# A change to a kernel

A Trainium2 kernel in Tile for eight cores. Each change is traced through the code before it is run; then its result is given, and at the end why.

## The inputs

From the reference program:

~~~python
kernel_name = 'mk_prb_d1_jaxref_r8_2254c7'
~~~

The reference program's inputs, by name, type and shape, before any split over the cores:

~~~text
L0_attn_x: bfloat16 [2, 1024, 512]
L0_attn_wq_a: bfloat16 [192, 512]
L0_attn_q_norm_w: bfloat16 [192]
L0_attn_wq_b: bfloat16 [6144, 192]
L0_attn_wkv_a: bfloat16 [128, 512]
L0_attn_kv_norm_w: bfloat16 [64]
L0_attn_wkv_b: bfloat16 [8192, 64]
L0_attn_wo: bfloat16 [512, 4096]
L0_ffn_w12: bfloat16 [1024, 512]
L0_ffn_b12: bfloat16 [1024]
L0_ffn_w3: bfloat16 [512, 512]
L0_ffn_b3: bfloat16 [512]
~~~

## The kernel

This version passes the check below.

~~~python
from collections import deque
import numpy as np
import ml_dtypes
import concourse.bass as bass
from concourse import mybir
BF = mybir.dt.bfloat16
F16 = mybir.dt.float16
F32 = mybir.dt.float32
AF = mybir.ActivationFunctionType
ALU = mybir.AluOpType
ET = mybir.EngineType
G8 = [list(range(8))]
C8 = ("core_a", "core_b", "hbm")
def input_shard_spec():
    return {
        "L0_attn_x": ("core_a", None, None),
        "L0_attn_wq_b": (C8, None),
        "L0_attn_wkv_b": (C8, None),
        "L0_attn_wo": (None, C8),
        "L0_ffn_w12": (C8, None),
        "L0_ffn_w3": (C8, None),
    }
def _tables():
    bf = ml_dtypes.bfloat16
    ident = np.eye(128, dtype=np.float32)
    perm = np.zeros((128, 128), np.float32)
    for hh in range(2):
        for i in range(32):
            for two in range(2):
                perm[hh * 64 + 2 * i + two, hh * 64 + two * 32 + i] = 1
    const = np.concatenate([ident, perm], axis=1).astype(bf)
    freqs = (1.0 / 10000.0 ** (np.arange(0, 64, 2, dtype=np.float32) / np.float32(64))).astype(np.float32)
    tabk = np.zeros((4, 128, 128), np.float32)
    tabq = np.zeros((4, 128, 512), np.float32)
    mask = np.zeros((4, 128, 128), np.float32)
    p = np.arange(128)
    for j in range(4):
        tok = 4 * np.arange(256) + j
        ang = (tok[None, :].astype(np.float32) * freqs[p % 32][:, None]).astype(np.float32)
        sign = np.where((p % 64) < 32, 1.0, -1.0)[:, None]
        tabq[j, :, 0:256] = np.cos(ang)
        tabq[j, :, 256:512] = np.sin(ang) * sign
        for i in range(2):
            t = (512 * i + 4 * p + j)[:, None].astype(np.float32)
            a = (t * freqs[None, :]).astype(np.float32)
            tabk[j, :, 32 * i:32 * i + 32] = np.cos(a)
            tabk[j, :, 64 + 32 * i:96 + 32 * i] = np.sin(a)
        key = 4 * (p % 32) + p // 32
        ok = (key[:, None] <= (4 * np.arange(32) + j)[None, :]).astype(np.float32)
        mask[j] = np.tile(ok, (1, 4))
    return const, tabk, tabq.astype(np.float16), mask.astype(bf)
def kernel(tc, ins, outs):
    nc = tc.nc
    out = outs[0]
    x = ins["L0_attn_x"]
    const_np, tabk_np, tabq_np, mask_np = _tables()
    const_d = nc.inline_tensor(const_np, name="const_tab")
    tabk_d = nc.inline_tensor(tabk_np, name="ropek_tab")
    tabq_d = nc.inline_tensor(tabq_np, name="ropeq_tab")
    mask_d = nc.inline_tensor(mask_np, name="mask_tab")
    with (
        tc.sbuf_pool(name="sb", bufs=1) as sb,
        tc.sbuf_pool(name="wk", bufs=2) as wk,
        tc.sbuf_pool(name="pt", bufs=6) as pt,
        tc.psum_pool(name="ps", bufs=1) as ps,
    ):
        def S_tile(shape, dt, name):
            return ps.tile(shape, dt, tag="S", bufs=3, name=name)
        def M_tile(shape, dt, name):
            return ps.tile(shape, dt, tag="M", bufs=2, name=name)
        W1all = sb.tile([96, 2, 8, 512], BF, name="W1all")
        kall = sb.tile([128, 8, 256], BF, name="kall")
        fall = sb.tile([128, 8, 768], BF, name="fall")
        oall = sb.tile([128, 2, 8, 512], BF, name="oall")
        og = sb.tile([128, 2, 8, 512], BF, name="og")
        def row(ap):
            return ap.rearrange("j p f -> p (j f)")
        cst = sb.tile([128, 256], BF, name="cst")
        wqn = sb.tile([128, 4, 192], BF, name="wqn")
        wkvb = sb.tile([128, 8, 64], BF, name="wkvb")
        wqp = sb.tile([128, 2, 192], BF, name="wqp")
        wkva = sb.tile([128, 512], BF, name="wkva")
        wqa = sb.tile([96, 2, 512], BF, name="wqa")
        w12 = sb.tile([128, 512], BF, name="w12")
        w3 = sb.tile([64, 512], BF, name="w3")
        xq = sb.tile([128, 2, 512], BF, name="xq")
        tabk = sb.tile([128, 128], F32, name="tabk")
        tabq = sb.tile([128, 512], F16, name="tabq")
        mask = sb.tile([128, 128], BF, name="mask")
        wo = sb.tile([128, 4, 512], BF, name="wo")
        kvw = sb.tile([128, 64], BF, name="kvw")
        b3 = sb.tile([128, 512], BF, name="b3")
        qnw_b = sb.tile([96, 2], BF, name="qnw_b")
        b12_b = sb.tile([128, 8], BF, name="b12_b")
        wqb = ins["L0_attn_wq_b"].rearrange("(h d) k -> d h k", h=4)
        man = tc.manual_schedule(engines={ET.PE, ET.Activation, ET.DVE, ET.Pool, ET.SP})
        col = tc.collective(replica_groups=G8, shared_outs=[W1all[:], kall[:], fall[:], oall[:], og[:]], sems=8, stream="w")
        ident, perm_p = cst[:, 0:128], cst[:, 128:256]
        mhalf = sb.tile([128, 4], F32, name="mhalf")
        Cv = sb.tile([128, 8, 65], BF, name="Cv")
        def rstd_of(dst, var, eps, mul, n):
            t = wk.tile([128, n], F32, tag="rs_t", name="rs_t")
            nc.vector.tensor_scalar(out=t[:], in0=var, scalar1=mul, scalar2=eps, op0=ALU.mult, op1=ALU.add)
            nc.gpsimd.tensor_tensor(out=dst, in0=t[:], in1=mhalf[:, 0:n], op=ALU.pow)
        with man, col as cc:
            j_sp = nc.sync.partition_id() % 4
            b_dve = nc.vector.partition_id() // 4
            nc.gpsimd.memset(mhalf[:], -0.5)
            nc.gpsimd.memset(Cv[:, :, 64:65], 1.0)
            xs = x[0].rearrange("(i p j) h -> p i j h", p=128, j=4)
            nc.scalar.dma_start(out=cst[:], in_=const_d[:, :])
            nc.scalar.dma_start(out=wkva[:], in_=ins["L0_attn_wkv_a"][:, :])
            nc.scalar.dma_start(out=wqn[:], in_=wqb[0:128])
            nc.sync.dma_start(out=xq[:], in_=xs[:, :, bass.ds(j_sp, 1), :].rearrange("p i j h -> p i (j h)"))
            nc.scalar.dma_start(out=wkvb[:], in_=ins["L0_attn_wkv_b"].rearrange("(h d) c -> d h c", d=128))
            for hh in range(2):
                nc.scalar.dma_start(out=wqp[64 * hh:64 * hh + 64], in_=wqb[128:192, hh::2, :])
            nc.sync.dma_start(out=tabk[:], in_=row(tabk_d[bass.ds(j_sp, 1), :, :]))
            nc.sync.dma_start(out=kvw[:], in_=ins["L0_attn_kv_norm_w"].rearrange("(o c) -> o c", o=1).to_broadcast([128, 64]))
            nc.sync.dma_start(out=wqa[:], in_=ins["L0_attn_wq_a"].rearrange("(k p) h -> p k h", p=96))
            nc.sync.dma_start(out=qnw_b[:], in_=ins["L0_attn_q_norm_w"].rearrange("(k p) -> p k", p=96))
            nc.sync.dma_start(out=tabq[:], in_=row(tabq_d[bass.ds(j_sp, 1), :, :]))
            nc.sync.dma_start(out=w12[:], in_=ins["L0_ffn_w12"][:, :])
            nc.sync.dma_start(out=w3[:], in_=ins["L0_ffn_w3"][:, :])
            nc.sync.dma_start(out=mask[:], in_=row(mask_d[bass.ds(j_sp, 1), :, :]))
            nc.sync.dma_start(out=wo[:], in_=ins["L0_attn_wo"].rearrange("(n p) d -> p n d", p=128))
            nc.sync.dma_start(out=b12_b[:], in_=ins["L0_ffn_b12"].rearrange("(r p) -> p r", p=128))
            nc.sync.dma_start(out=b3[:], in_=ins["L0_ffn_b3"].rearrange("(o c) -> o c", o=1).to_broadcast([128, 512]))
            s_w1, s_k, s_f, s_o, s_g = cc.sems[0:2], cc.sems[2], cc.sems[3], cc.sems[4:6], cc.sems[6:8]
            def send(dst, src, sem):
                inc = cc.remote_dma_broadcast_einops(dst, src, remote_sem=sem, repeat="R p f -> S p R f")
                cc.wait_inc(sem, inc, acquire=[dst])
            def bank(tag, shape, dt, name):
                return ps.tile(shape, dt, tag=tag, bufs=1, name=name)
            warm = sb.tile([128, 4], F32, name="warm")
            nc.scalar.activation(out=warm[:], in_=mhalf[:], func=AF.Exp)
            st = sb.tile([128, 2, 6], F32, name="st")
            mv = sb.tile([128, 2, 2], F32, name="mv")
            for i in range(2):
                nc.vector.bn_stats(out=st[:, i, :], in_=xq[:, i, :])
                nc.vector.bn_aggr(out=mv[:, i, :], in_=st[:, i, :])
            rs = sb.tile([128, 2], F32, name="rs")
            rstd_of(rs[:], mv[:, :, 1], 1e-5, 1.0, 2)
            xn = sb.tile([128, 2, 512], BF, name="xn")
            for i in range(2):
                nc.vector.tensor_scalar(out=xn[:, i, :], in0=xq[:, i, :], scalar1=mv[:, i, 0:1], scalar2=rs[:, i:i + 1],
                                        op0=ALU.subtract, op1=ALU.mult)
            wkvaT = sb.tile([128, 4, 128], BF, name="wkvaT")
            pst = S_tile([128, 4, 128], BF, "wkvaT_ps")
            for kc in range(4):
                nc.tensor.transpose(pst[:, kc, :], wkva[:, 128 * kc:128 * kc + 128], ident)
            nc.scalar.copy(out=wkvaT[:], in_=pst[:])
            W1 = sb.tile([96, 2, 2, 2, 128], BF, name="W1")
            qcps = S_tile([96, 2, 2, 2, 64], F32, "qc_ps")
            for p in range(2):
                for kh in range(2):
                    for hh in range(2):
                        h = 2 * p + hh
                        nc.tensor.matmul(qcps[:, p, kh, 1 - hh, :], wqn[:, h, 96 * kh:96 * kh + 96], wkvb[:, 2 * h, :],
                                         start=True, stop=True)
            peps = S_tile([96, 2, 2, 128], BF, "pe_ps")
            for p in range(2):
                for kh in range(2):
                    nc.tensor.transpose(peps[:, p, kh, :], wqp[:, p, 96 * kh:96 * kh + 96], perm_p)
            def w1_evict(p):
                nc.scalar.copy(out=W1[:, p, 0], in_=qcps[:, p].rearrange("a k h c -> a k (h c)"))
                nc.scalar.copy(out=W1[:, p, 1], in_=peps[:, p])
            def w1_send(p):
                send(W1all[:, p], W1[:, p].rearrange("a t k c -> a (t k c)"), s_w1[p])
            w1_evict(0)
            w1_send(0)
            xT = sb.tile([128, 4, 256], BF, name="xT")
            for i in range(2):
                pst = M_tile([128, 4, 128], BF, "xT_ps")
                for kc in range(4):
                    nc.tensor.transpose(pst[:, kc, :], xn[:, i, 128 * kc:128 * kc + 128], ident)
                if i == 0:
                    nc.scalar.copy(out=xT[:, :, 0:128], in_=pst[:])
                else:
                    nc.vector.tensor_copy(out=xT[:, :, 128:256], in_=pst[:])
            wqaT = sb.tile([128, 4, 192], BF, name="wqaT")
            pst = bank("acc", [128, 4, 192], BF, "wqaT_ps")
            for kc in range(4):
                for kh in range(2):
                    nc.tensor.transpose(pst[:, kc, 96 * kh:96 * kh + 96], wqa[:, kh, 128 * kc:128 * kc + 128], ident[0:96, 0:96])
            nc.scalar.copy(out=wqaT[:], in_=pst[:])
            kvps = bank("pv0", [128, 2, 128], F32, "kv_ps")
            for i in range(2):
                for kc in range(4):
                    nc.tensor.matmul(kvps[:, i, :], xT[:, kc, 128 * i:128 * i + 128], wkvaT[:, kc, :], start=kc == 0, stop=kc == 3)
            ssq = sb.tile([128, 2], F32, name="kssq")
            junk = sb.tile([128, 192], F32, name="junk")
            for i in range(2):
                nc.scalar.activation(out=junk[:, 0:64], in_=kvps[:, i, 0:64], func=AF.Square, accum_out=ssq[:, i:i + 1])
            kcat = sb.tile([128, 2, 128], BF, name="kcat")
            kpay = sb.tile([128, 256], BF, name="kpay")
            pe = kvps[:, :, 64:128].rearrange("p i (f two) -> p two i f", two=2)
            ck = tabk[:, 0:64].rearrange("p (i f) -> p i f", i=2)
            sk = tabk[:, 64:128].rearrange("p (i f) -> p i f", i=2)
            rt = sb.tile([128, 4, 2, 32], F32, name="rt")
            nc.vector.tensor_tensor(out=rt[:, 0], in0=pe[:, 0], in1=ck, op=ALU.mult)
            nc.vector.tensor_tensor(out=rt[:, 1], in0=pe[:, 1], in1=sk, op=ALU.mult)
            krs = sb.tile([128, 2], F32, name="krs")
            rstd_of(krs[:], ssq[:], 1e-6, 1.0 / 64, 2)
            nc.vector.tensor_tensor(out=rt[:, 2], in0=pe[:, 0], in1=sk, op=ALU.mult)
            nc.vector.tensor_tensor(out=rt[:, 3], in0=pe[:, 1], in1=ck, op=ALU.mult)
            nc.vector.tensor_tensor(out=kcat[:, :, 0:32], in0=rt[:, 0], in1=rt[:, 1], op=ALU.subtract)
            nc.vector.tensor_tensor(out=kcat[:, :, 32:64], in0=rt[:, 2], in1=rt[:, 3], op=ALU.add)
            kTps = S_tile([128, 256], BF, "kT_ps")
            for i in range(2):
                nc.vector.scalar_tensor_tensor(out=kcat[:, i, 64:128], in0=kvps[:, i, 0:64], scalar=krs[:, i:i + 1], in1=kvw[:],
                                               op0=ALU.mult, op1=ALU.mult)
            qaps = bank("pv1", [128, 2, 192], F32, "qa_ps")
            for i in range(2):
                for kc in range(4):
                    nc.tensor.matmul(qaps[:, i, :], xT[:, kc, 128 * i:128 * i + 128], wqaT[:, kc, :], start=kc == 0, stop=kc == 3)
            for i in range(2):
                nc.tensor.transpose(kTps[:, 128 * i:128 * i + 128], kcat[:, i, :], ident)
            nc.vector.tensor_copy(out=kpay[:], in_=kTps[:])
            send(kall[:], kpay[:], s_k)
            qssq = sb.tile([128, 2], F32, name="qssq")
            for i in range(2):
                nc.scalar.activation(out=junk[:], in_=qaps[:, i, :], func=AF.Square, accum_out=qssq[:, i:i + 1])
            w1_evict(1)
            qrs = sb.tile([128, 2], F32, name="qrs")
            rstd_of(qrs[:], qssq[:], 1e-6, 1.0 / 192, 2)
            w1_send(1)
            qan = sb.tile([128, 2, 192], BF, name="qan")
            for i in range(2):
                nc.vector.tensor_scalar(out=qan[:, i, :], in0=qaps[:, i, :], scalar1=qrs[:, i:i + 1], scalar2=None, op0=ALU.mult)
            qnw = sb.tile([96, 2], F32, name="qnw")
            nc.vector.tensor_copy(out=qnw[:], in_=qnw_b[:])
            qaT = sb.tile([96, 2, 256], BF, name="qaT")
            qTps = S_tile([96, 2, 256], BF, "qT_ps")
            fpay = sb.tile([128, 768], BF, name="fpay")
            pst = bank("acc", [128, 768], BF, "f_ps")
            for kc in range(4):
                nc.tensor.transpose(pst[:, 128 * kc:128 * kc + 128], w12[:, 128 * kc:128 * kc + 128], ident)
            for mc in range(4):
                nc.tensor.transpose(pst[:, 512 + 64 * mc:576 + 64 * mc], w3[:, 128 * mc:128 * mc + 128], ident[0:64, 0:64])
            nc.scalar.copy(out=fpay[:], in_=pst[:])
            for kh in range(2):
                for i in range(2):
                    nc.tensor.transpose(qTps[:, kh, 128 * i:128 * i + 128], qan[:, i, 96 * kh:96 * kh + 96], ident)
                nc.vector.tensor_scalar(out=qaT[:, kh, :], in0=qTps[:, kh, :], scalar1=qnw[:, kh:kh + 1], scalar2=None, op0=ALU.mult)
            QAs = [sb.tile([128, 8, 4, 32], BF, name=f"QA{s}") for s in range(4)]
            QBs = [sb.tile([128, 8, 4, 32], BF, name=f"QB{s}") for s in range(4)]
            cosq = tabq[:, 0:256].unsqueeze(1).to_broadcast([128, 2, 256])
            sinq = tabq[:, 256:512].unsqueeze(1).to_broadcast([128, 2, 256])
            def qproj(sp, half):
                p, u = sp // 2, sp % 2
                QA, QB = QAs[sp], QBs[sp]
                pss = []
                for ty in (1, 0):
                    pq = M_tile([128, 2, 256], F32, f"q{ty}_ps")
                    for rr in range(2):
                        r = 4 * u + 2 * half + rr
                        for kh in range(2):
                            nc.tensor.matmul(pq[:, rr, :], W1all[:, p, r, ty * 256 + kh * 128:ty * 256 + kh * 128 + 128],
                                             qaT[:, kh, :], start=kh == 0, stop=kh == 1)
                    pss.append(pq)
                pqpe, pqc = pss
                def qv(t, lo):
                    return t[lo:lo + 64, :, 2 * half:2 * half + 2, :].rearrange("p g h m -> p h g m")
                def sv(t, lo):
                    return t[lo:lo + 64].rearrange("p h (g m) -> p h g m", m=32)
                raw = wk.tile([128, 2, 256], BF, tag="raw", name="raw")
                t1 = wk.tile([128, 2, 256], BF, tag="t1", name="t1")
                t2 = wk.tile([128, 2, 256], BF, tag="t2", name="t2")
                nc.vector.tensor_copy(out=raw[:], in_=pqpe[:])
                for a in range(4):
                    b = a ^ 1
                    eng = nc.vector if a < 2 else nc.gpsimd
                    eng.tensor_tensor(out=t2[32 * a:32 * a + 32], in0=raw[32 * b:32 * b + 32], in1=sinq[32 * b:32 * b + 32], op=ALU.mult)
                nc.scalar.copy(out=qv(QB, 0), in_=sv(pqc, 0))
                nc.scalar.copy(out=qv(QA, 64), in_=sv(pqc, 64))
                nc.vector.tensor_tensor(out=t1[:], in0=raw[:], in1=cosq, op=ALU.mult)
                nc.vector.tensor_tensor(out=qv(QA, 0), in0=sv(t1, 0), in1=sv(t2, 0), op=ALU.add)
                nc.vector.tensor_tensor(out=qv(QB, 64), in0=sv(t1, 64), in1=sv(t2, 64), op=ALU.add)
            def send_f():
                send(fall[:], fpay[:], s_f)
            def send_o(p):
                send(oall[:, p], opay[:, p, :], s_o[p])
            send_f()
            qproj(0, 0)
            qproj(0, 1)
            KA = sb.tile([128, 8, 4, 32], BF, name="KA")
            KB = sb.tile([128, 8, 4, 32], BF, name="KB")
            def ksel(lo):
                return kall[lo:lo + 64, bass.ds(b_dve * 4, 4), :].rearrange("p j (k m) -> p j k m", m=32)
            def kdst(K, lo):
                return K[lo:lo + 64].rearrange("p k j m -> p j k m")
            nc.vector.tensor_copy(out=KA[:].rearrange("p k j m -> p j k m"),
                                  in_=kall[:, bass.ds(b_dve * 4, 4), :].rearrange("p j (k m) -> p j k m", m=32))
            nc.vector.tensor_copy(out=kdst(KB, 0), in_=ksel(64))
            nc.vector.tensor_copy(out=kdst(KB, 64), in_=ksel(0))
            KAf = KA[:].rearrange("p k j m -> p k (j m)")
            KBf = KB[:].rearrange("p k j m -> p k (j m)")
            cps = bank("acc", [128, 8, 64], BF, "c_ps")
            for k in range(8):
                nc.tensor.transpose(cps[:, k, :], KBf[0:64, k, :], ident[0:64, 0:64])
            nc.vector.tensor_copy(out=Cv[:, :, 0:64], in_=cps[:])
            woT = sb.tile([128, 4, 512], BF, name="woT")
            opay = sb.tile([128, 2, 512], BF, name="opay")
            def wo_trans(hp):
                pst = M_tile([128, 2, 512], BF, "wo_ps")
                for hh in range(2):
                    h = 2 * hp + hh
                    for nb in range(4):
                        nc.tensor.transpose(pst[:, hh, 128 * nb:128 * nb + 128], wo[:, nb, 128 * h:128 * h + 128], ident)
                nc.vector.tensor_copy(out=woT[:, 2 * hp:2 * hp + 2, :], in_=pst[:])
            def wo_absorb(p):
                pso = M_tile([128, 512], F32, "ov_ps")
                for hh in range(2):
                    h = 2 * p + hh
                    nc.tensor.matmul(pso[64 * hh:64 * hh + 64, :], wkvb[:, 2 * h + 1, :], woT[:, h, :], start=True, stop=True)
                nc.vector.tensor_copy(out=opay[:, p, :], in_=pso[:])
                send_o(p)
            b12 = sb.tile([128, 8], F32, name="b12")
            b12h = sb.tile([128, 8], F32, name="b12h")
            xb = sb.tile([128, 2, 512], F32, name="xb")
            x4 = sb.tile([128, 4, 256], BF, name="x4")
            osb = sb.tile([128, 2, 512], BF, name="osb")
            rall = sb.tile([128, 2, 8, 4], F32, name="rall")
            scale = 1.0 / float(np.sqrt(np.float32(192.0)))
            def small_prep():
                nc.gpsimd.tensor_copy(out=b12[:], in_=b12_b[:])
                nc.gpsimd.tensor_scalar(out=b12h[:], in0=b12_b[:], scalar1=0.5, scalar2=None, op0=ALU.mult)
                for i in range(2):
                    nc.gpsimd.tensor_tensor(out=xb[:, i, :], in0=xq[:, i, :], in1=b3[:], op=ALU.add)
            def ffn1(m):
                pf = M_tile([128, 2, 256], F32, "f12_ps")
                for t in range(2):
                    for kc in range(4):
                        nc.tensor.matmul(pf[:, t, :], fall[:, 4 * t + m, 128 * kc:128 * kc + 128], xT[:, kc, :],
                                         start=kc == 0, stop=kc == 3)
                th = wk.tile([128, 256], F32, tag="th", name="th")
                a = wk.tile([128, 256], F32, tag="fa", name="fa")
                v = wk.tile([128, 256], F32, tag="fv", name="fv")
                nc.scalar.activation(out=th[:], in_=pf[:, 0, :], func=AF.Tanh, scale=0.5, bias=b12h[:, m:m + 1])
                nc.vector.tensor_scalar(out=a[:], in0=pf[:, 0, :], scalar1=b12[:, m:m + 1], scalar2=0.5, op0=ALU.add, op1=ALU.mult)
                nc.vector.scalar_tensor_tensor(out=v[:], in0=pf[:, 1, :], scalar=b12[:, 4 + m:5 + m], in1=a[:], op0=ALU.add, op1=ALU.mult)
                nc.vector.scalar_tensor_tensor(out=x4[:, m, :], in0=th[:], scalar=1.0, in1=v[:], op0=ALU.add, op1=ALU.mult)
            accs = {}
            def ffn2(tb):
                accs[tb] = ps.tile([128, 512], F32, tag="acc", bufs=1, name=f"acc{tb}")
                for mc in range(4):
                    nc.tensor.matmul(accs[tb][:], x4[:, mc, 128 * tb:128 * tb + 128], fall[:, :, 512 + 64 * mc:576 + 64 * mc],
                                     start=mc == 0, stop=False, skip_group_check=True)
            OTs = {}
            def otrans(tb, sp, On):
                tp = M_tile([128, 4, 128], BF, "oT_ps")
                for g in range(4):
                    nc.tensor.transpose(tp[:, g, :], On[:, g, :], ident)
                OT = wk.tile([128, 4, 4, 32], BF, tag="OT", bufs=5, name="OT")
                nc.vector.tensor_copy(out=OT[:], in_=tp[:].rearrange("p g (h m) -> p h g m", h=4))
                OTs[tb, sp] = OT
            def oproj(tb, sp):
                p, u = sp // 2, sp % 2
                OT = OTs[tb, sp]
                for h in range(4):
                    nc.tensor.matmul(accs[tb][:], OT[:, h].rearrange("p g m -> p (g m)"), oall[:, p, 4 * u + h, :],
                                     start=False, stop=(sp == 3 and h == 3), skip_group_check=True)
            ov = out.rearrange("b (i p j) h -> i p b (j h)", p=128, j=4)
            def ship(tb):
                nc.vector.tensor_tensor(out=osb[:, tb, :], in0=accs[tb][:], in1=xb[:, tb, :], op=ALU.add)
                send(og[:, tb], osb[:, tb, :], s_g[tb])
                nc.sync.dma_start(out=ov[tb], in_=og[:, tb].rearrange("p (b j) f -> p b (j f)", b=2))
            def chunk_list(tb):
                o = 4 * tb
                ch = [[(s, o + g, o + g) for g in range(4)] for s in (0, 1)]
                for k in range(o):
                    ch += [[(s, k, o + g) for g in range(4)] for s in (0, 1)]
                for s in (0, 1):
                    ch.append([(s, o, o + 1), (s, o, o + 2), (s, o, o + 3), (s, o + 2, o + 3)])
                ch.append([(s, o + 1, o + g) for s in (0, 1) for g in (2, 3)])
                return ch
            steps, pvseq = [], []
            for tb in (1, 0):
                for sp in range(4):
                    ch = chunk_list(tb)
                    first = len(steps)
                    steps += [(tb, sp, c, ch[c]) for c in range(len(ch))]
                    pvseq += [first + c for c in range(2, len(ch))] + [first, first + 1]
            last_of = {}
            for k in pvseq:
                last_of[steps[k][0], steps[k][1]] = k
            Ptiles, pvt, fillers = {}, {}, deque()
            def emit_S(n):
                tb, sp, c, ch = steps[n]
                Q = (QAs[sp], QBs[sp])
                sps = S_tile([128, 512], F32, "s_ps")
                i = 0
                while i < 4:
                    e = i
                    while e < 3 and ch[e + 1][:2] == ch[i][:2] and ch[e + 1][2] == ch[e][2] + 1:
                        e += 1
                    s, k, g0 = ch[i]
                    w = e - i + 1
                    nc.tensor.matmul(sps[:, 128 * i:128 * (i + w)], (KAf, KBf)[s][:, k, :],
                                     Q[s][:, g0:g0 + w].rearrange("p g h m -> p (g h m)"), start=True, stop=True)
                    i = e + 1
                P = pt.tile([128, 4, 128], BF, tag="Pd" if c < 2 else "P", bufs=4 if c < 2 else 6, name="P")
                nc.scalar.activation(out=P[:].rearrange("p u f -> p (u f)"), in_=sps[:], func=AF.Exp, scale=scale)
                if c < 2:
                    nc.gpsimd.tensor_tensor(out=P[:], in0=P[:], in1=mask[:].unsqueeze(1).to_broadcast([128, 4, 128]), op=ALU.mult)
                Ptiles[n] = P
            def emit_PV(n):
                tb, sp, c, ch = steps[n]
                if (tb, sp) not in pvt:
                    pvt[tb, sp] = [ps.tile([128, 512], F32, tag=f"pv{s}", bufs=1, name=f"pv{s}") for s in range(2)]
                    pvt[tb, sp].append([0, 0])
                total = sum(1 for t in steps if t[0] == tb and t[1] == sp for (s, k, g) in t[3] if s == 0)
                P = Ptiles.pop(n)
                for i, (s, k, g) in enumerate(ch):
                    cnt = pvt[tb, sp][2]
                    gg = g % 4
                    nc.tensor.matmul(pvt[tb, sp][s][:, gg * 65:gg * 65 + 65], P[:, i, :], Cv[:, k, :],
                                     start=cnt[s] == 0, stop=cnt[s] == total - 1, skip_group_check=True)
                    cnt[s] += 1
                if n == last_of[tb, sp]:
                    On = wk.tile([128, 4, 128], BF, tag="On", name="On")
                    for s in range(2):
                        pvv = pvt[tb, sp][s][:, 0:260].rearrange("p (g c) -> p g c", c=65)
                        rv = rall[:, tb, 2 * sp + s, :]
                        nc.vector.reciprocal(out=rv, in_=pvv[:, :, 64])
                        nc.vector.tensor_tensor(out=On[:, :, 64 * s:64 * s + 64], in0=pvv[:, :, 0:64],
                                                in1=rv.unsqueeze(2).to_broadcast([128, 4, 64]), op=ALU.mult)
                    after_set(tb, sp, On)
            now = [0]
            def push(cost, fn, *args, at=0):
                fillers.append((at, cost, lambda: fn(*args)))
            def after_set(tb, sp, On):
                push(300, otrans, tb, sp, On, at=now[0] + 2)
                if tb == 1 and sp == 1:
                    push(1050, ffn2, 1)
                    push(1050, oproj, 1, 0)
                if tb == 1 and sp >= 1 or tb == 0:
                    push(1050, oproj, tb, sp, at=now[0] + 4)
                if sp == 3:
                    push(100, ship, tb, at=now[0] + 4)
                    if tb == 1:
                        push(1050, ffn2, 0)
            for sp in (1, 2, 3):
                push(1060, qproj, sp, 0)
                push(1060, qproj, sp, 1)
                if sp == 1:
                    push(530, wo_trans, 0)
                    push(530, wo_absorb, 0)
                    push(530, wo_trans, 1)
                    push(530, wo_absorb, 1)
                    push(0, small_prep)
            for m in range(4):
                push(1050, ffn1, m, at=14)
            credit = 0
            n_steps = len(steps)
            for i in range(n_steps + 4):
                now[0] = i
                if i < n_steps:
                    emit_S(i)
                if i >= 4:
                    emit_PV(pvseq[i - 4])
                credit = min(credit + 420, 900)
                while fillers and fillers[0][0] <= i and credit > 0:
                    _, cost, fn = fillers.popleft()
                    credit -= cost
                    fn()
            while fillers:
                fillers.popleft()[2]()
~~~

## The check

Each version is built for the chip and then run in the instruction-level simulator with its race detector on. The run must end, and the outputs must be finite and agree with the reference within bounds. A version can fail by a data race, a semaphore race, a deadlock, NaN or inf, wrong values, a read of memory that it has not written, or a refusal by the build. The simulator fills memory that was never written with NaN and refuses most reads of bytes that still belong to an earlier tile. Tile gives a tile its slot at its first write; tiles of one tag take their slots in the order in which the code first writes them, while other ready work may be reordered; a deadlock over slots is found when the kernel is built. The race detector takes semaphore waits and drains, with what follows from them, as order. Queue order serves between TensorE's matmuls and transposes, except in the row-tile case below; on another engine it does not order a compute instruction's write after an earlier compute instruction's read, whatever the distance. It also counts as data races, when nothing orders them, two engines on one PSUM bank and 32-partition quadrant, reads included; two matmuls from different row tiles of one tiling mode into one bank and quadrant; and two Pool instructions in which different Q7 cores both read or both write the same 16 partitions, the cores being counted from each operand's start partition. A wait on an engine's compute instruction covers its earlier compute instructions. Most reads of SBUF or PSUM bytes last written under another tensor's name are refused, padding included.

## Change 1, to the kernel above

~~~diff
--- before.py
+++ after.py
@@ -28,7 +28,9 @@
         for i in range(32):
             for two in range(2):
                 perm[hh * 64 + 2 * i + two, hh * 64 + two * 32 + i] = 1
-    const = np.concatenate([ident, perm], axis=1).astype(bf)
+    swap = np.zeros((128, 128), np.float32)
+    swap[np.arange(128) ^ 32, np.arange(128)] = 1
+    const = np.concatenate([ident, perm, swap], axis=1).astype(bf)
     freqs = (1.0 / 10000.0 ** (np.arange(0, 64, 2, dtype=np.float32) / np.float32(64))).astype(np.float32)
     tabk = np.zeros((4, 128, 128), np.float32)
     tabq = np.zeros((4, 128, 512), np.float32)
@@ -37,7 +39,7 @@
     for j in range(4):
         tok = 4 * np.arange(256) + j
         ang = (tok[None, :].astype(np.float32) * freqs[p % 32][:, None]).astype(np.float32)
-        sign = np.where((p % 64) < 32, 1.0, -1.0)[:, None]
+        sign = np.where((p % 64) < 32, -1.0, 1.0)[:, None]
         tabq[j, :, 0:256] = np.cos(ang)
         tabq[j, :, 256:512] = np.sin(ang) * sign
         for i in range(2):
@@ -75,10 +77,10 @@
         og = sb.tile([128, 2, 8, 512], BF, name="og")
         def row(ap):
             return ap.rearrange("j p f -> p (j f)")
-        cst = sb.tile([128, 256], BF, name="cst")
+        cst = sb.tile([128, 384], BF, name="cst")
         wqn = sb.tile([128, 4, 192], BF, name="wqn")
         wkvb = sb.tile([128, 8, 64], BF, name="wkvb")
-        wqp = sb.tile([128, 2, 192], BF, name="wqp")
+        wqp = sb.tile([64, 4, 192], BF, name="wqp")
         wkva = sb.tile([128, 512], BF, name="wkva")
         wqa = sb.tile([96, 2, 512], BF, name="wqa")
         w12 = sb.tile([128, 512], BF, name="w12")
@@ -95,17 +97,20 @@
         wqb = ins["L0_attn_wq_b"].rearrange("(h d) k -> d h k", h=4)
         man = tc.manual_schedule(engines={ET.PE, ET.Activation, ET.DVE, ET.Pool, ET.SP})
         col = tc.collective(replica_groups=G8, shared_outs=[W1all[:], kall[:], fall[:], oall[:], og[:]], sems=8, stream="w")
-        ident, perm_p = cst[:, 0:128], cst[:, 128:256]
-        mhalf = sb.tile([128, 4], F32, name="mhalf")
+        ident, perm_p, perm_s = cst[:, 0:128], cst[:, 128:256], cst[:, 256:384]
+        epsq = sb.tile([128, 2], F32, name="epsq")
+        wd = sb.tile([128, 512], BF, name="wd")
         Cv = sb.tile([128, 8, 65], BF, name="Cv")
         def rstd_of(dst, var, eps, mul, n):
             t = wk.tile([128, n], F32, tag="rs_t", name="rs_t")
-            nc.vector.tensor_scalar(out=t[:], in0=var, scalar1=mul, scalar2=eps, op0=ALU.mult, op1=ALU.add)
-            nc.gpsimd.tensor_tensor(out=dst, in0=t[:], in1=mhalf[:, 0:n], op=ALU.pow)
+            nc.scalar.activation(out=t[:], in_=var, func=AF.Ln, scale=mul, bias=epsq[:, eps:eps + 1])
+            nc.scalar.activation(out=dst, in_=t[:], func=AF.Exp, scale=-0.5)
         with man, col as cc:
             j_sp = nc.sync.partition_id() % 4
             b_dve = nc.vector.partition_id() // 4
-            nc.gpsimd.memset(mhalf[:], -0.5)
+            nc.gpsimd.memset(wd[:], 0.0)
+            nc.gpsimd.memset(epsq[:, 0:1], 1e-5)
+            nc.gpsimd.memset(epsq[:, 1:2], 1e-6)
             nc.gpsimd.memset(Cv[:, :, 64:65], 1.0)
             xs = x[0].rearrange("(i p j) h -> p i j h", p=128, j=4)
             nc.scalar.dma_start(out=cst[:], in_=const_d[:, :])
@@ -113,34 +118,40 @@
             nc.scalar.dma_start(out=wqn[:], in_=wqb[0:128])
             nc.sync.dma_start(out=xq[:], in_=xs[:, :, bass.ds(j_sp, 1), :].rearrange("p i j h -> p i (j h)"))
             nc.scalar.dma_start(out=wkvb[:], in_=ins["L0_attn_wkv_b"].rearrange("(h d) c -> d h c", d=128))
-            for hh in range(2):
-                nc.scalar.dma_start(out=wqp[64 * hh:64 * hh + 64], in_=wqb[128:192, hh::2, :])
+            nc.scalar.dma_start(out=wqa[:], in_=ins["L0_attn_wq_a"].rearrange("(k p) h -> p k h", p=96))
+            nc.scalar.dma_start(out=wqp[:], in_=wqb[128:192])
             nc.sync.dma_start(out=tabk[:], in_=row(tabk_d[bass.ds(j_sp, 1), :, :]))
             nc.sync.dma_start(out=kvw[:], in_=ins["L0_attn_kv_norm_w"].rearrange("(o c) -> o c", o=1).to_broadcast([128, 64]))
-            nc.sync.dma_start(out=wqa[:], in_=ins["L0_attn_wq_a"].rearrange("(k p) h -> p k h", p=96))
             nc.sync.dma_start(out=qnw_b[:], in_=ins["L0_attn_q_norm_w"].rearrange("(k p) -> p k", p=96))
             nc.sync.dma_start(out=tabq[:], in_=row(tabq_d[bass.ds(j_sp, 1), :, :]))
+            nc.sync.dma_start(out=mask[:], in_=row(mask_d[bass.ds(j_sp, 1), :, :]))
             nc.sync.dma_start(out=w12[:], in_=ins["L0_ffn_w12"][:, :])
             nc.sync.dma_start(out=w3[:], in_=ins["L0_ffn_w3"][:, :])
-            nc.sync.dma_start(out=mask[:], in_=row(mask_d[bass.ds(j_sp, 1), :, :]))
-            nc.sync.dma_start(out=wo[:], in_=ins["L0_attn_wo"].rearrange("(n p) d -> p n d", p=128))
-            nc.sync.dma_start(out=b12_b[:], in_=ins["L0_ffn_b12"].rearrange("(r p) -> p r", p=128))
-            nc.sync.dma_start(out=b3[:], in_=ins["L0_ffn_b3"].rearrange("(o c) -> o c", o=1).to_broadcast([128, 512]))
+            def late_loads():
+                nc.vector.tensor_copy(out=wo[0:1, 0, 0:1], in_=kpay[0:1, 0:1])
+                nc.sync.dma_start(out=wo[:], in_=ins["L0_attn_wo"].rearrange("(n p) d -> p n d", p=128))
+                nc.sync.dma_start(out=b12_b[:], in_=ins["L0_ffn_b12"].rearrange("(r p) -> p r", p=128))
+                nc.sync.dma_start(out=b3[:], in_=ins["L0_ffn_b3"].rearrange("(o c) -> o c", o=1).to_broadcast([128, 512]))
             s_w1, s_k, s_f, s_o, s_g = cc.sems[0:2], cc.sems[2], cc.sems[3], cc.sems[4:6], cc.sems[6:8]
             def send(dst, src, sem):
                 inc = cc.remote_dma_broadcast_einops(dst, src, remote_sem=sem, repeat="R p f -> S p R f")
                 cc.wait_inc(sem, inc, acquire=[dst])
             def bank(tag, shape, dt, name):
                 return ps.tile(shape, dt, tag=tag, bufs=1, name=name)
-            warm = sb.tile([128, 4], F32, name="warm")
-            nc.scalar.activation(out=warm[:], in_=mhalf[:], func=AF.Exp)
+            warm = sb.tile([128, 2], F32, name="warm")
+            nc.scalar.activation(out=warm[:], in_=epsq[:], func=AF.Ln)
+            wps = bank("pv1", [128, 512], F32, "wps")
+            def spin(n, w=512):
+                for _ in range(n):
+                    nc.tensor.matmul(wps[:, 0:w], wd[:, 0:128], wd[:, 0:w], start=True, stop=True)
+            spin(6)
             st = sb.tile([128, 2, 6], F32, name="st")
             mv = sb.tile([128, 2, 2], F32, name="mv")
             for i in range(2):
                 nc.vector.bn_stats(out=st[:, i, :], in_=xq[:, i, :])
                 nc.vector.bn_aggr(out=mv[:, i, :], in_=st[:, i, :])
             rs = sb.tile([128, 2], F32, name="rs")
-            rstd_of(rs[:], mv[:, :, 1], 1e-5, 1.0, 2)
+            rstd_of(rs[:], mv[:, :, 1], 0, 1.0, 2)
             xn = sb.tile([128, 2, 512], BF, name="xn")
             for i in range(2):
                 nc.vector.tensor_scalar(out=xn[:, i, :], in0=xq[:, i, :], scalar1=mv[:, i, 0:1], scalar2=rs[:, i:i + 1],
@@ -151,6 +162,9 @@
                 nc.tensor.transpose(pst[:, kc, :], wkva[:, 128 * kc:128 * kc + 128], ident)
             nc.scalar.copy(out=wkvaT[:], in_=pst[:])
             W1 = sb.tile([96, 2, 2, 2, 128], BF, name="W1")
+            spin(3)
+            wqaT = sb.tile([128, 4, 192], BF, name="wqaT")
+            pst = bank("acc", [128, 4, 192], BF, "wqaT_ps")
             qcps = S_tile([96, 2, 2, 2, 64], F32, "qc_ps")
             for p in range(2):
                 for kh in range(2):
@@ -158,33 +172,30 @@
                         h = 2 * p + hh
                         nc.tensor.matmul(qcps[:, p, kh, 1 - hh, :], wqn[:, h, 96 * kh:96 * kh + 96], wkvb[:, 2 * h, :],
                                          start=True, stop=True)
-            peps = S_tile([96, 2, 2, 128], BF, "pe_ps")
-            for p in range(2):
-                for kh in range(2):
-                    nc.tensor.transpose(peps[:, p, kh, :], wqp[:, p, 96 * kh:96 * kh + 96], perm_p)
-            def w1_evict(p):
-                nc.scalar.copy(out=W1[:, p, 0], in_=qcps[:, p].rearrange("a k h c -> a k (h c)"))
-                nc.scalar.copy(out=W1[:, p, 1], in_=peps[:, p])
-            def w1_send(p):
-                send(W1all[:, p], W1[:, p].rearrange("a t k c -> a (t k c)"), s_w1[p])
-            w1_evict(0)
-            w1_send(0)
-            xT = sb.tile([128, 4, 256], BF, name="xT")
-            for i in range(2):
-                pst = M_tile([128, 4, 128], BF, "xT_ps")
-                for kc in range(4):
-                    nc.tensor.transpose(pst[:, kc, :], xn[:, i, 128 * kc:128 * kc + 128], ident)
-                if i == 0:
-                    nc.scalar.copy(out=xT[:, :, 0:128], in_=pst[:])
-                else:
-                    nc.vector.tensor_copy(out=xT[:, :, 128:256], in_=pst[:])
-            wqaT = sb.tile([128, 4, 192], BF, name="wqaT")
-            pst = bank("acc", [128, 4, 192], BF, "wqaT_ps")
+            spin(2, 256)
             for kc in range(4):
                 for kh in range(2):
                     nc.tensor.transpose(pst[:, kc, 96 * kh:96 * kh + 96], wqa[:, kh, 128 * kc:128 * kc + 128], ident[0:96, 0:96])
-            nc.scalar.copy(out=wqaT[:], in_=pst[:])
+            peps = S_tile([96, 2, 2, 2, 64], BF, "pe_ps")
+            for h in range(4):
+                for kh in range(2):
+                    nc.tensor.transpose(peps[:, h // 2, kh, h % 2, :], wqp[:, h, 96 * kh:96 * kh + 96], perm_p[0:64, 0:64])
+            def w1_send(p):
+                send(W1all[:, p], W1[:, p].rearrange("a t k c -> a (t k c)"), s_w1[p])
+            xT = sb.tile([128, 4, 256], BF, name="xT")
+            for i in range(2):
+                px = M_tile([128, 4, 128], BF, "xT_ps")
+                for kc in range(4):
+                    nc.tensor.transpose(px[:, kc, :], xn[:, i, 128 * kc:128 * kc + 128], ident)
+                if i == 0:
+                    nc.scalar.copy(out=xT[:, :, 0:128], in_=px[:])
+                else:
+                    nc.vector.tensor_copy(out=xT[:, :, 128:256], in_=px[:])
+            nc.scalar.copy(out=W1[:, :, 0].rearrange("a p k c -> a p (k c)"), in_=qcps[:].rearrange("a p k h c -> a p (k h c)"))
+            nc.vector.tensor_copy(out=W1[:, 0, 1], in_=peps[:, 0].rearrange("a k h c -> a k (h c)"))
+            w1_send(0)
             kvps = bank("pv0", [128, 2, 128], F32, "kv_ps")
+            spin(2)
             for i in range(2):
                 for kc in range(4):
                     nc.tensor.matmul(kvps[:, i, :], xT[:, kc, 128 * i:128 * i + 128], wkvaT[:, kc, :], start=kc == 0, stop=kc == 3)
@@ -201,7 +212,7 @@
             nc.vector.tensor_tensor(out=rt[:, 0], in0=pe[:, 0], in1=ck, op=ALU.mult)
             nc.vector.tensor_tensor(out=rt[:, 1], in0=pe[:, 1], in1=sk, op=ALU.mult)
             krs = sb.tile([128, 2], F32, name="krs")
-            rstd_of(krs[:], ssq[:], 1e-6, 1.0 / 64, 2)
+            rstd_of(krs[:], ssq[:], 1, 1.0 / 64, 2)
             nc.vector.tensor_tensor(out=rt[:, 2], in0=pe[:, 0], in1=sk, op=ALU.mult)
             nc.vector.tensor_tensor(out=rt[:, 3], in0=pe[:, 1], in1=ck, op=ALU.mult)
             nc.vector.tensor_tensor(out=kcat[:, :, 0:32], in0=rt[:, 0], in1=rt[:, 1], op=ALU.subtract)
@@ -210,39 +221,44 @@
             for i in range(2):
                 nc.vector.scalar_tensor_tensor(out=kcat[:, i, 64:128], in0=kvps[:, i, 0:64], scalar=krs[:, i:i + 1], in1=kvw[:],
                                                op0=ALU.mult, op1=ALU.mult)
-            qaps = bank("pv1", [128, 2, 192], F32, "qa_ps")
+            nc.scalar.copy(out=wqaT[:], in_=pst[:])
+            qaps = S_tile([128, 2, 192], F32, "qa_ps")
             for i in range(2):
                 for kc in range(4):
                     nc.tensor.matmul(qaps[:, i, :], xT[:, kc, 128 * i:128 * i + 128], wqaT[:, kc, :], start=kc == 0, stop=kc == 3)
+            spin(1)
             for i in range(2):
                 nc.tensor.transpose(kTps[:, 128 * i:128 * i + 128], kcat[:, i, :], ident)
             nc.vector.tensor_copy(out=kpay[:], in_=kTps[:])
             send(kall[:], kpay[:], s_k)
+            late_loads()
+            nc.vector.tensor_copy(out=W1[:, 1, 1], in_=peps[:, 1].rearrange("a k h c -> a k (h c)"))
+            w1_send(1)
             qssq = sb.tile([128, 2], F32, name="qssq")
             for i in range(2):
                 nc.scalar.activation(out=junk[:], in_=qaps[:, i, :], func=AF.Square, accum_out=qssq[:, i:i + 1])
-            w1_evict(1)
             qrs = sb.tile([128, 2], F32, name="qrs")
-            rstd_of(qrs[:], qssq[:], 1e-6, 1.0 / 192, 2)
-            w1_send(1)
+            rstd_of(qrs[:], qssq[:], 1, 1.0 / 192, 2)
             qan = sb.tile([128, 2, 192], BF, name="qan")
-            for i in range(2):
-                nc.vector.tensor_scalar(out=qan[:, i, :], in0=qaps[:, i, :], scalar1=qrs[:, i:i + 1], scalar2=None, op0=ALU.mult)
+            nc.vector.tensor_scalar(out=qan[:, 0, :], in0=qaps[:, 0, :], scalar1=qrs[:, 0:1], scalar2=None, op0=ALU.mult)
+            nc.scalar.activation(out=qan[:, 1, :], in_=qaps[:, 1, :], func=AF.Copy, scale=qrs[:, 1:2])
             qnw = sb.tile([96, 2], F32, name="qnw")
             nc.vector.tensor_copy(out=qnw[:], in_=qnw_b[:])
             qaT = sb.tile([96, 2, 256], BF, name="qaT")
-            qTps = S_tile([96, 2, 256], BF, "qT_ps")
             fpay = sb.tile([128, 768], BF, name="fpay")
             pst = bank("acc", [128, 768], BF, "f_ps")
             for kc in range(4):
                 nc.tensor.transpose(pst[:, 128 * kc:128 * kc + 128], w12[:, 128 * kc:128 * kc + 128], ident)
             for mc in range(4):
                 nc.tensor.transpose(pst[:, 512 + 64 * mc:576 + 64 * mc], w3[:, 128 * mc:128 * mc + 128], ident[0:64, 0:64])
-            nc.scalar.copy(out=fpay[:], in_=pst[:])
+            qTps = [S_tile([96, 256], BF, f"qT_ps{kh}") for kh in range(2)]
             for kh in range(2):
                 for i in range(2):
-                    nc.tensor.transpose(qTps[:, kh, 128 * i:128 * i + 128], qan[:, i, 96 * kh:96 * kh + 96], ident)
-                nc.vector.tensor_scalar(out=qaT[:, kh, :], in0=qTps[:, kh, :], scalar1=qnw[:, kh:kh + 1], scalar2=None, op0=ALU.mult)
+                    nc.tensor.transpose(qTps[kh][:, 128 * i:128 * i + 128], qan[:, i, 96 * kh:96 * kh + 96], ident)
+            spin(2)
+            nc.vector.tensor_scalar(out=qaT[:, 0, :], in0=qTps[0][:], scalar1=qnw[:, 0:1], scalar2=None, op0=ALU.mult)
+            nc.scalar.activation(out=qaT[:, 1, :], in_=qTps[1][:], func=AF.Copy, scale=qnw[:, 1:2])
+            nc.scalar.copy(out=fpay[:], in_=pst[:])
             QAs = [sb.tile([128, 8, 4, 32], BF, name=f"QA{s}") for s in range(4)]
             QBs = [sb.tile([128, 8, 4, 32], BF, name=f"QB{s}") for s in range(4)]
             cosq = tabq[:, 0:256].unsqueeze(1).to_broadcast([128, 2, 256])
@@ -264,19 +280,34 @@
                     return t[lo:lo + 64, :, 2 * half:2 * half + 2, :].rearrange("p g h m -> p h g m")
                 def sv(t, lo):
                     return t[lo:lo + 64].rearrange("p h (g m) -> p h g m", m=32)
-                raw = wk.tile([128, 2, 256], BF, tag="raw", name="raw")
-                t1 = wk.tile([128, 2, 256], BF, tag="t1", name="t1")
-                t2 = wk.tile([128, 2, 256], BF, tag="t2", name="t2")
-                nc.vector.tensor_copy(out=raw[:], in_=pqpe[:])
-                for a in range(4):
-                    b = a ^ 1
-                    eng = nc.vector if a < 2 else nc.gpsimd
-                    eng.tensor_tensor(out=t2[32 * a:32 * a + 32], in0=raw[32 * b:32 * b + 32], in1=sinq[32 * b:32 * b + 32], op=ALU.mult)
+                raw = wk.tile([128, 2, 256], BF, tag="raw", bufs=6, name="raw")
+                t1 = wk.tile([128, 2, 256], BF, tag="t1", bufs=6, name="t1")
+                if sp == 0:
+                    swp = ps.tile([128, 2, 256], F32, tag=("pv0", "acc")[half], bufs=1, name="sw_ps")
+                    nc.scalar.copy(out=raw[:], in_=pqpe[:])
+                    nc.tensor.matmul(swp[:].rearrange("p r f -> p (r f)"), perm_s, raw[:].rearrange("p r f -> p (r f)"), start=True, stop=True)
+                else:
+                    swp = wk.tile([128, 2, 256], BF, tag="swp", bufs=6, name="swp")
+                    nc.vector.tensor_copy(out=raw[:], in_=pqpe[:])
+                    for a in range(4):
+                        b = a ^ 1
+                        nc.sync.dma_start(out=swp[32 * a:32 * a + 32], in_=raw[32 * b:32 * b + 32])
+                nc.vector.tensor_tensor(out=t1[:], in0=raw[:], in1=cosq, op=ALU.mult)
                 nc.scalar.copy(out=qv(QB, 0), in_=sv(pqc, 0))
                 nc.scalar.copy(out=qv(QA, 64), in_=sv(pqc, 64))
-                nc.vector.tensor_tensor(out=t1[:], in0=raw[:], in1=cosq, op=ALU.mult)
-                nc.vector.tensor_tensor(out=qv(QA, 0), in0=sv(t1, 0), in1=sv(t2, 0), op=ALU.add)
-                nc.vector.tensor_tensor(out=qv(QB, 64), in0=sv(t1, 64), in1=sv(t2, 64), op=ALU.add)
+                def finish():
+                    t2 = wk.tile([128, 2, 256], BF, tag="t2", name="t2")
+                    nc.vector.tensor_tensor(out=t2[:], in0=swp[:], in1=sinq, op=ALU.mult)
+                    nc.vector.tensor_tensor(out=qv(QA, 0), in0=sv(t1, 0), in1=sv(t2, 0), op=ALU.add)
+                    nc.vector.tensor_tensor(out=qv(QB, 64), in0=sv(t1, 64), in1=sv(t2, 64), op=ALU.add)
+                if sp == 0:
+                    finish()
+                else:
+                    push(0, finish, at=now[0] + 7)
+            fillers = deque()
+            now = [0]
+            def push(cost, fn, *args, at=0):
+                fillers.append((at, cost, lambda: fn(*args)))
             def send_f():
                 send(fall[:], fpay[:], s_f)
             def send_o(p):
@@ -317,7 +348,7 @@
                 nc.vector.tensor_copy(out=opay[:, p, :], in_=pso[:])
                 send_o(p)
             b12 = sb.tile([128, 8], F32, name="b12")
-            b12h = sb.tile([128, 8], F32, name="b12h")
+            b12n = sb.tile([128, 8], F32, name="b12n")
             xb = sb.tile([128, 2, 512], F32, name="xb")
             x4 = sb.tile([128, 4, 256], BF, name="x4")
             osb = sb.tile([128, 2, 512], BF, name="osb")
@@ -325,7 +356,7 @@
             scale = 1.0 / float(np.sqrt(np.float32(192.0)))
             def small_prep():
                 nc.gpsimd.tensor_copy(out=b12[:], in_=b12_b[:])
-                nc.gpsimd.tensor_scalar(out=b12h[:], in0=b12_b[:], scalar1=0.5, scalar2=None, op0=ALU.mult)
+                nc.gpsimd.tensor_scalar(out=b12n[:], in0=b12_b[:], scalar1=-1.0, scalar2=None, op0=ALU.mult)
                 for i in range(2):
                     nc.gpsimd.tensor_tensor(out=xb[:, i, :], in0=xq[:, i, :], in1=b3[:], op=ALU.add)
             def ffn1(m):
@@ -334,13 +365,12 @@
                     for kc in range(4):
                         nc.tensor.matmul(pf[:, t, :], fall[:, 4 * t + m, 128 * kc:128 * kc + 128], xT[:, kc, :],
                                          start=kc == 0, stop=kc == 3)
-                th = wk.tile([128, 256], F32, tag="th", name="th")
+                e = wk.tile([128, 256], F32, tag="fe", name="fe")
                 a = wk.tile([128, 256], F32, tag="fa", name="fa")
-                v = wk.tile([128, 256], F32, tag="fv", name="fv")
-                nc.scalar.activation(out=th[:], in_=pf[:, 0, :], func=AF.Tanh, scale=0.5, bias=b12h[:, m:m + 1])
-                nc.vector.tensor_scalar(out=a[:], in0=pf[:, 0, :], scalar1=b12[:, m:m + 1], scalar2=0.5, op0=ALU.add, op1=ALU.mult)
-                nc.vector.scalar_tensor_tensor(out=v[:], in0=pf[:, 1, :], scalar=b12[:, 4 + m:5 + m], in1=a[:], op0=ALU.add, op1=ALU.mult)
-                nc.vector.scalar_tensor_tensor(out=x4[:, m, :], in0=th[:], scalar=1.0, in1=v[:], op0=ALU.add, op1=ALU.mult)
+                nc.scalar.activation(out=e[:], in_=pf[:, 0, :], func=AF.Exp, scale=-1.0, bias=b12n[:, m:m + 1])
+                nc.vector.tensor_scalar(out=e[:], in0=e[:], scalar1=1e30, scalar2=1.0, op0=ALU.min, op1=ALU.add)
+                nc.vector.scalar_tensor_tensor(out=a[:], in0=pf[:, 0, :], scalar=b12[:, m:m + 1], in1=e[:], op0=ALU.add, op1=ALU.divide)
+                nc.vector.scalar_tensor_tensor(out=x4[:, m, :], in0=pf[:, 1, :], scalar=b12[:, 4 + m:5 + m], in1=a[:], op0=ALU.add, op1=ALU.mult)
             accs = {}
             def ffn2(tb):
                 accs[tb] = ps.tile([128, 512], F32, tag="acc", bufs=1, name=f"acc{tb}")
@@ -385,7 +415,7 @@
             last_of = {}
             for k in pvseq:
                 last_of[steps[k][0], steps[k][1]] = k
-            Ptiles, pvt, fillers = {}, {}, deque()
+            Ptiles, pvt = {}, {}
             def emit_S(n):
                 tb, sp, c, ch = steps[n]
                 Q = (QAs[sp], QBs[sp])
@@ -427,9 +457,6 @@
                         nc.vector.tensor_tensor(out=On[:, :, 64 * s:64 * s + 64], in0=pvv[:, :, 0:64],
                                                 in1=rv.unsqueeze(2).to_broadcast([128, 4, 64]), op=ALU.mult)
                     after_set(tb, sp, On)
-            now = [0]
-            def push(cost, fn, *args, at=0):
-                fillers.append((at, cost, lambda: fn(*args)))
             def after_set(tb, sp, On):
                 push(300, otrans, tb, sp, On, at=now[0] + 2)
                 if tb == 1 and sp == 1:
@@ -461,9 +488,12 @@
                 if i >= 4:
                     emit_PV(pvseq[i - 4])
                 credit = min(credit + 420, 900)
-                while fillers and fillers[0][0] <= i and credit > 0:
-                    _, cost, fn = fillers.popleft()
-                    credit -= cost
-                    fn()
+                while credit > 0:
+                    f = next((f for f in fillers if f[0] <= i), None)
+                    if f is None:
+                        break
+                    fillers.remove(f)
+                    credit -= f[1]
+                    f[2]()
             while fillers:
                 fillers.popleft()[2]()
~~~

### Trace

1. The diff in order.
 - Constant table: `swap` added, `cst` becomes [128, 384]; the sign of `tabq` flips.
 - `wqp` becomes [64, 4, 192], loaded by one DMA.
 - `mhalf` becomes `epsq` [128, 2] and `wd` [128, 512]; `rstd_of` becomes Ln then Exp on ScalarE.
 - DMAs are reordered; `late_loads` puts a one-element DVE write into `wo` before its load.
 - `wps` on tag `pv1`, with `spin` matmuls.
 - `wqaT_ps` on `acc` is written earlier and evicted later; `peps` is [96, 2, 2, 2, 64]; `xT_ps` is renamed `px`; W1 evictions are split over ACT and DVE.
 - `qaps` moves from `pv1` to tag S; `qan` is split over DVE and ACT; `qTps` becomes two S tiles.
 - `qproj`: swap by matmul into `pv0`/`acc` (sp 0), or by SP DMA into `swp` (sp 1..3); the RoPE tail becomes `finish`, pushed as a filler.
 - `ffn1`: Exp and divide in place of Tanh.
 - The filler loop takes the first eligible entry instead of only the head.

2. Swap and sign. `swap[np.arange(128) ^ 32, np.arange(128)] = 1` used as lhsT gives out[m] = raw[m ^ 32]. The DMA form copies quadrant a^1 into a, the same map. The first half of a head needs x1·cos − x2·sin, and the new sign is −1 for p % 64 < 32, applied at the destination. This agrees.

3. `wqp`. `wqb[128:192]` is [64, 4, 192]. Before, partition block hh and index p held head hh + 2p; now `peps[:, h // 2, kh, h % 2, :]` takes head h, so p = h//2 and hh = h%2. `perm_p[0:64, 0:64]` is the upper block of the block-diagonal permutation. The same values result.

4. Is every `epsq` byte written before `warm` reads it? The two memsets write columns 0:1 and 1:2, and `wd` is set before `spin`. Both are tracked tiles, so Tile orders Pool before ACT and PE.

5. Do tag S slots cycle? First writes in order: wkvaT_ps slot 0, qc_ps 1, pe_ps 2, qa_ps 0, kT_ps 1, qT_ps0 1, qT_ps1 2. qa_ps needs `wkvaT`'s copy, issued earlier. kT_ps needs the `qcps` copy, also earlier. qT_ps0 needs the `kpay` copy, issued before. qT_ps1 needs both `peps` reads, and `W1[:, 1, 1]` is copied before. No cycle.

6. Single banks. `acc`: wqaT_ps, f_ps, sw_ps (half 1), cps. `pv0`: kv_ps, sw_ps (half 0), then the PV tiles. `pv1`: wps, whose last use is `spin(2)` after the qT transposes, then the PV tile. Could the half 1 sw matmul block PE for ever? It waits for `raw` on ACT and for the fpay copy, which precedes it on ACT; neither needs a later PE instruction.

7. Two engines on one bank: `qaps` is read by DVE (`qan[:, 0]`) and ACT (`qan[:, 1]`). The Trainium skill's PSUM page says such reads collide. They are accesses to one tensor, whose same-bank pairs Tile serializes. `pf` in `ffn1` is the same kind of pair, and is ordered likewise.

8. `ffn1`: e = exp(−(x + b)), clamped at 1e30, plus 1, and (x + b)/e is silu; then times the second branch. This is the former expression 0.5(x + b)(1 + tanh). A large finite e is clamped by the min.

9. `late_loads`: `wo[0:1, 0, 0:1]` reads `kpay`, written two lines before; the DMA overwrites it in tracked order. Fine.

10. `finish` under the new loop. `push(0, finish, at=now[0] + 7)` appends at the back. The loop takes `next((f for f in fillers if f[0] <= i), None)`, the first eligible entry from the front. Question: does `finish` for sp 1 run before sp 1's scores read `QAs[1]`?
 Readers: `chunk_list(1)` has o = 4: 2 + 4·2 + 2 + 1 = 13 chunks. So steps 0..12 are sp 0, and step 13 is sp 1, c 0. `emit_S(13)` is called at the start of trip 13, before that trip's fillers.
 Initial deque: q10, q11, wt0, wa0, wt1, wa1, small_prep, q20, q21, q30, q31, ffn1 ×4 (at 14).

11. Credits by hand, +420 per trip.
 - i = 0: 420, q10 runs, −640; F10 appended with at 7.
 - i = 1: −220. i = 2: 200, q11, −860; F11 appended with at 9.
 - i = 3: −440. i = 4: −20. i = 5: 400, wt0, −130.
 - i = 6: 290, wa0, −240. i = 7: 180; F10 is now eligible, but wt1 stands in front with at 0, so wt1 runs, −350.
 - i = 8: 70, wa1, −460. i = 9: −40.
 - i = 10: 380, small_prep (cost 0), then q20, −680.
 - i = 11: −260. i = 12: 160, q21, −900.
 - i = 13: `emit_S(13)` is issued. Neither F10 nor F11 has run.
 At i = 15 the credit is 360 and q30 goes first; from i = 14 the ffn1 entries also stand ahead. The zero cost of `finish` does not help, since position in the deque decides.

12. What `emit_S(13)` reads: `ch` is (0, 4..7, 4..7), so one matmul with moving operand `QAs[1][:, 4:8]` over all 128 partitions. By then `qproj(1, half)` has written only `qv(QB, 0)` and `qv(QA, 64)`, that is QB partitions 0–63 and QA partitions 64–127. QA partitions 0–63 are written only in `finish`: `out=qv(QA, 0)`.
 Could another line write them? `QAs` are bufs=1 tiles with separate names, with no memset and no other writer. Could Tile reorder the later write before the read? Program order makes it a write after read, and PE and DVE are under `manual_schedule`. The read therefore meets bytes never written, on every schedule.

13. Slots of `t1` and `swp`: six slots against six pending halves of sp 1..3, with sp 0's `t1` released by its immediate `finish`. No slot deadlock arises ahead of the read.

14. Weighing. The layout, swap, slot and bank questions close. The unfinished RoPE half of `QAs[1]` does not: at step 13 the score matmul reads 64 partitions that no earlier instruction wrote. This is certain, not schedule dependent, and is met at the read itself, before any NaN reaches an output. The forecast is a read of never-written memory, with NaN as the neighbouring label.

Verdict before the run: it reads memory that it has not written, or goes out of bounds (chance of passing: 3 in 100).

### Result

The version deadlocked.

~~~text
concourse.bass_interp.DeadlockException: Deadlock detected!
Tile acc0_1201 (needed by I-1202, InstMatmult from kernel.py::378) is waiting for a slot of tag 'acc' of pool 'ps' (bufs=1); all of that tag's slots are held by acc1_934.
If the tiles on a line above must be live at the same time, raise bufs= for their tag or give some of them another tag.
Core 0, ins I-1203, InstMatmult from kernel.py::378 deadlocked waiting for instruction I-1202, InstMatmult from kernel.py::378 to start in instruction I-1203
Core 0, ins I-1204, InstMatmult from kernel.py::378 deadlocked waiting for instruction I-1203, InstMatmult from kernel.py::378 to start in instruction I-1204
Core 0, ins I-1207, InstMatmult from kernel.py::430 deadlocked waiting for instruction I-1205, InstMatmult from kernel.py::378 to start in instruction I-1207
Core 0, ins I-1208, InstMatmult from kernel.py::430 deadlocked waiting for instruction I-1207, InstMatmult from kernel.py::430 to start in instruction I-1208
Core 0, ins I-1210, InstActivation from kernel.py::434 deadlocked waiting for instruction I-1207, InstMatmult from kernel.py::430 to complete in instruction I-1210
Core 0, ins I-1210, InstActivation from kernel.py::434 deadlocked waiting for instruction I-1208, InstMatmult from kernel.py::430 to complete in instruction I-1210
Core 0, ins I-1213, InstMatmult from kernel.py::448 deadlocked waiting for instruction I-1208, InstMatmult from kernel.py::430 to start in instruction I-1213
Core 0, ins I-1214, InstMatmult from kernel.py::448 deadlocked waiting for instruction I-1213, InstMatmult from kernel.py::448 to start in instruction I-1214
Core 0, ins I-1215, InstMatmult from kernel.py::448 deadlocked waiting for instruction I-1213, InstMatmult from /opt
~~~

## Trying a fix

`acc0_1201`, first written by I-1202 (line 378), waits for the single `acc` slot, held by `acc1_934`; the later S and PV matmuls (430, 448) queue behind it on TensorE. The message is cut at its end. On trip 55 `after_set(1, 3)` pushes `oproj` and `ship` at trip 59 but `ffn2, 0` at 0. The new loop, `next((f for f in fillers if f[0] <= i), None)`, skips them and emits `ffn2(0)` first. The last uses of `acc1` then follow it in the queue that it blocks. `ffn2(0)` must not become eligible before `ship(1)`; the same trip and its place behind `ship` give that, while the new loop stays. The build stopped before the separate fault of steps 10 to 12 could show. The same loop lets a `finish` wait behind eligible entries past trip 13, so it belongs at the front.

~~~diff
--- before.py
+++ after.py
@@ -304,5 +304,5 @@
                     finish()
                 else:
-                    push(0, finish, at=now[0] + 7)
+                    fillers.appendleft((now[0] + 7, 0, finish))
             fillers = deque()
             now = [0]
@@ -468,5 +468,5 @@
                     push(100, ship, tb, at=now[0] + 4)
                     if tb == 1:
-                        push(1050, ffn2, 0)
+                        push(1050, ffn2, 0, at=now[0] + 4)
             for sp in (1, 2, 3):
                 push(1060, qproj, sp, 0)
~~~

Counted by hand, `oproj(1, 3)` runs on trip 59 and `ship(1)` then `ffn2(0)` on trip 60, so `acc1` is released first. The six deferred `finish` calls run on trips 7, 10, 17, 20, 22 and 25, before scores 13, 26 and 39. The two `On` slots and five `OT` slots stay in order. No new tile is added. What remains is a numerical or race fault elsewhere in this large change, hidden by the build failure. Chance of passing: 82 in 100.

The patched version stopped with an error in the simulator.

~~~text
concourse.bass_interp.WorkerFailure: Worker process crashed during simulation: 1 (exit code 1), 2 (exit code 1), 3 (exit code 1), 4 (exit code 1), 5 (exit code 1), 6 (exit code 1), 7 (exit code 1), 8 (exit code 1)
Worker 1 raised NotImplementedError: DVE TensorScalarPtr wait:S[DVE_88]>=67 out=[dt.float32@fa_771_set:[[256, 128], [1, 256]]] in=[dt.float32@f12_ps_761_set:[[512, 128], [1, 256]], dt.float32@b12_397_set:[[8, 128], [1, 1]], dt.float32@fe_770_set:[[256, 128], [1, 256]]] op0=AluOpType.add reverse0=False op1=AluOpType.divide reverse1=False apply_transpose=False is_tensor_scalar_addr=False is_scalar_tensor_tensor=True is_tensor_tensor_scan=False negate_second_output=False  update:S[DVE_88]++1 layer=timed_kernel: divide has no VectorE implementation on trn2 (neuron-cc rejects it); use GpSimd
(The other workers' errors are in this exception's `raised`, and on stderr.)
~~~

### A second try, on top of the first

The first fault is gone: the slot message no longer appears and the run gets into `ffn1`, so another fault that the build failure hid now shows. Workers 1 to 8 crashed, and worker 1 names a VectorE instruction with `fa` as output, `f12_ps`, `b12` and `fe` as inputs, `op0` add and `op1` divide: `divide has no VectorE implementation on trn2`. That is the line of change 1 that writes `a[:]` with `op1=ALU.divide`. It is the only divide printed. GpSimd, which the message offers, cannot take it, since `pf` lies in PSUM. The repair can form (x + b)/e on VectorE. Inverting `e` in place with `nc.vector.reciprocal`, which the kernel already uses for `rv`, and then multiplying keeps the Exp form. The clamp bounds `e` between 1 and about 1e30, so its reciprocal is finite and nonzero.

~~~diff
--- before.py
+++ after.py
@@ -370,5 +370,6 @@
                 nc.scalar.activation(out=e[:], in_=pf[:, 0, :], func=AF.Exp, scale=-1.0, bias=b12n[:, m:m + 1])
                 nc.vector.tensor_scalar(out=e[:], in0=e[:], scalar1=1e30, scalar2=1.0, op0=ALU.min, op1=ALU.add)
-                nc.vector.scalar_tensor_tensor(out=a[:], in0=pf[:, 0, :], scalar=b12[:, m:m + 1], in1=e[:], op0=ALU.add, op1=ALU.divide)
+                nc.vector.reciprocal(out=e[:], in_=e[:])
+                nc.vector.scalar_tensor_tensor(out=a[:], in0=pf[:, 0, :], scalar=b12[:, m:m + 1], in1=e[:], op0=ALU.add, op1=ALU.mult)
                 nc.vector.scalar_tensor_tensor(out=x4[:, m, :], in0=pf[:, 1, :], scalar=b12[:, 4 + m:5 + m], in1=a[:], op0=ALU.add, op1=ALU.mult)
             accs = {}
~~~

The only printed divide is gone, and add with mult in one `scalar_tensor_tensor` already runs here. `a` becomes (x + b) times 1/(1 + exp(-(x + b))), the same silu. The in-place reciprocal reads and writes one fp32 tile of the same engine, ordered by tracking, and needs no new tile or slot. The score reads past step 13 and the later projection are still unproven by a full run; a race or wrong value there is the remaining risk. Chance of passing: 86 in 100.

The patched version passed the check.

The run confirms that both order repairs and the reciprocal together pass the check; none was tested alone, and a chip did not run it. The patch cures the faults for the check. It gives up the fused divide for one more VectorE instruction in each `ffn1`. `finish` stays early enough by credit counts, with no guard. In the first try, "The last uses of `acc1` then follow it in the queue" holds for `oproj` alone: `ship` reads on VectorE. So "must not become eligible before `ship(1)`" asks for more than the TensorE queue does: `ffn2(0)` has to stand behind `oproj(1, 3)`, and its place behind `ship(1)` is a sufficient order.

## Why change 1 failed

Change 1 breaks three rules, and only the first stopped its build. A `bufs=1` tag gives its slot on only after the earlier tile's last use, and `tc.manual_schedule` keeps TensorE in written order, so a later tile's first matmul must not be written ahead of a TensorE instruction that the earlier tile's release needs, here the matmuls of `oproj(1, 3)`. The old loop, which looked only at `fillers[0]`, guaranteed this through the order of the pushes in `after_set`.

The second rule is the check's: bytes must be written before most reads of them, a score matmul's included. Before the change `qproj` wrote `QAs` and `QBs` in full by itself, so its place ahead of the scores was enough. With `finish` split off, that half needs its own place ahead of them. The build failure kept this read from being simulated, and no run showed it.

The third comes from the simulator: VectorE has no divide on trn2. The old `ffn1` used only `ALU.add` and `ALU.mult` there, after a Tanh on ScalarE.

On a chip. The build stops while the instructions are being ordered, so no program exists and nothing reaches a chip.

The trace in hindsight. Step 6 listed the users of `acc` as "wqaT_ps, f_ps, sw_ps (half 1), cps" and stopped; the two later users in `ffn2`, `acc1` and `acc0`, were never visited. Step 10 saw that the loop takes the first eligible entry, yet tested this only on `finish`. The pushes of `after_set(1, 3)` needed the same test.

The counts of steps 10 and 11 hold, and so does the order that step 12 concludes: trip 13 comes before either `finish` of sp 1. Step 12 is wrong about "one matmul": the four entries of `ch` have k = 4, 5, 6 and 7, and the merge test `ch[e + 1][:2] == ch[i][:2]` asks for equal k, so `emit_S(13)` issues four matmuls, each reading one group of `QAs[1]`.

Step 8 proved the algebra of `(x + b)/e` but did not ask whether VectorE has the operation; the first try's forecast missed this too, expecting only a numerical or race fault.

Step 14 was wrong that the slot questions close, since `acc` was still open. It also put the simulated read first without asking whether the build would finish. Step 1 has a slip without effect: the variable `pst` becomes `px`, while the tile keeps the name `xT_ps`.

To carry over. When a work queue changes from head-only to first-eligible, list the entries that share a tag with fewer slots than tiles, and every pair that writes and reads one tile, and check whether the later one can now be issued first. A slot deadlock stops the build, so it comes before any read fault in simulation. For each new ALU operation, check that its engine has it as well as that the algebra is right.
